# A change to a kernel

A Trainium2 kernel in raw Bass. Each change is traced through the code before it is run; then its result is given, and at the end why.

## The inputs

The reference program's inputs, by name, type and shape:

~~~text
L0_attn_u: float32 [4, 2048, 512]
L0_attn_W_omega: float32 [64, 512]
L0_attn_b_omega: float32 [64]
L0_attn_W_zeta: float32 [64, 512]
L0_attn_b_zeta: float32 [64]
L0_attn_W_B: float32 [128, 512]
L0_attn_b_B: float32 [128]
L0_attn_C: float32 [512, 128]
L0_attn_D_mat: float32 [512, 512]
L0_ffn_W_r: float32 [512, 512]
L0_ffn_W_k: float32 [512, 512]
L0_ffn_W_v: float32 [512, 512]
L0_ffn_mu_r: float32 [512]
L0_ffn_mu_k: float32 [512]
L0_c: float32 [4, 512]
L0_wmod: float32 [512, 3072]
~~~

## The kernel

This version passes the check below. Parts that the changes do not touch are left out, as marked.

~~~python
from contextlib import ExitStack
import numpy as np
import concourse.bass as bass
from concourse import mybir
F32 = mybir.dt.float32
F32R = mybir.dt.float32r
ALU = mybir.AluOpType
ACT = mybir.ActivationFunctionType
B, T, D, M = 4, 2048, 512, 64
P = 128
KC = D // P
CHUNK, UNIT, HALF = 512, 256, 256
CPB = T // CHUNK
UPB = T // UNIT
NCHUNK, NUNIT = B * CPB, B * UPB
TPU, TPC = UNIT // P, CHUNK // P
TOP = 4
DT, OMEGA_MIN, OMEGA_MAX, EPS, GATE_MIN = 0.01, 1e-4, 100.0, 1e-5, 0.25
EXP_CAP = 1e30
A_K, A_R, B_K, B_R, FIRST_K, FIRST_R, SHIFT, NTAB = 0, 4, 8, 12, 16, 20, 24, 28
STEP_ZETA, STEP_OMEGA, STEP_RECIPROCAL = 1, 3, 5
STEP_PREFIX = STEP_RECIPROCAL + 11 + 4 * (TOP - 1) + 5 * ((HALF >> TOP).bit_length() - 1)
STEP_ROOTS = STEP_PREFIX + 6
STEPS = STEP_ROOTS + 2 * (TOP - 1) + 5
EDGES = 2 + 3 * (UPB - 1)
WARM = (20, 8)
def build(nc, d):
    ctx = ExitStack()
    with ctx:
        def sb(name, shape, dt=F32):
            return ctx.enter_context(nc.sbuf_tensor(name, shape, dt))
        def sem(name):
            return ctx.enter_context(nc.semaphore(name))
# ... lines 34 to 52 left out
        gate_a = sb("gate_a", [P, D])
        gate_b = sb("gate_b", [P, D])
        minus_half = sb("minus_half", [P, TPC])
        x_in = sb("x_in", [P, TPC, D])
        gate_cols = sb("gate_cols", [P, 3, 2, B * D // P])
        sum1 = sb("sum1", [P, TPC])
        norm_bias1 = sb("norm_bias1", [P, TPC])
        neg_mean1 = sb("neg_mean1", [P, TPC])
        sq1 = sb("sq1", [P, TPC])
        var1 = sb("var1", [P, TPC])
        bn_parts = sb("bn_parts", [P, TPC, 6])
        bn = sb("bn", [P, TPC, 2])
        square_out1 = sb("square_out1", [P, 2, D], mybir.dt.bfloat16)
        square_out2 = sb("square_out2", [P, 2, D], mybir.dt.bfloat16)
        rstd1 = sb("rstd1", [P, TPC])
        h_full = sb("h_full", [P, KC, CHUNK])
        h = [[sb(f"h_{n}{i}", [P, KC, CHUNK], F32R) for n in ("hi", "lo")] for i in range(2)]
        x2 = sb("x2", [P, 4, TPU, D])
        sum2 = sb("sum2", [P, 2, TPU])
        neg_mean2 = sb("neg_mean2", [P, 2, TPU])
        sq2 = sb("sq2", [P, 2, TPU])
# ... lines 74 to 78 left out
        with nc.sbuf_tensor("stage_mix", [P, 2, KC, D], F32) as stage_mix:
            pass
        mixs = [[sb(f"mix_{n}_{w}", [P, KC, UNIT], F32R) for w in ("hi", "lo")] for n in "kr"]
        with nc.sbuf_tensor("stage_kk", [P, KC, D], F32) as stage_kk:
            pass
        kks = [sb(f"kk_{m}", [P, KC, UNIT], F32R) for m in ("hi", "lo")]
        with nc.sbuf_tensor("stage_out", [P, KC, D], F32) as stage_out:
            pass
        xn2 = sb("xn2", [P, TPU, D])
        rt = sb("rt", [P, TPU, D])
# ... lines 89 to 104 left out
        STAGE = {"sa": x2_a, "ca": x2_b, "proj": kk[:, :, :].rearrange("p a (c t) -> p (a c) t", c=2),
                 "wd": stage_out, "wc": xs, "ga": x2_a, "gb": mix_place, "cb": stage_mix[:, 1], "sb": mix_place,
                 "wk": stage_mix[:, 0], "wr": x2_b, "wv": stage_kk}
        def banks(name):
            return ctx.enter_context(nc.psum_tensor(name, [P, 2, 512], F32))
        ps_kr, ps_tv, ps_pt, ps_cd = banks("ps_kr"), banks("ps_tv"), banks("ps_pt"), banks("ps_cd")
# ... lines 111 to 133 left out
        s_xin = sem("s_xin")
        s_sum1 = sem("s_sum1")
        s_mean1 = sem("s_mean1")
        s_sq1 = sem("s_sq1")
        s_var1 = sem("s_var1")
        s_rstd1 = sem("s_rstd1")
        s_norm_bias1 = sem("s_norm_bias1")
        s_xn1 = sem("s_xn1")
        s_t1 = sem("s_t1")
        s_h = sem("s_h")
        s_h_hi, s_h_lo = sem("s_h_hi"), sem("s_h_lo")
        s_p = sem("s_p")
        s_pev = sem("s_pev")
        s_wexp = sem("s_wexp")
        s_softln = sem("s_softln")
# ... lines 149 to 154 left out
        s_cd = sem("s_cd")
        s_gated = sem("s_gated")
        s_x2 = sem("s_x2")
        s_mean2, s_sq2, s_var2 = sem("s_mean2"), sem("s_sq2"), sem("s_var2")
# ... lines 159 to 169 left out
        s_rt = sem("s_rt")
        s_rv = sem("s_rv")
        s_rvg = sem("s_rvg")
        s_out = sem("s_out")
        s_stored = sem("s_stored")
        x_rows = d["x"].rearrange("(q i p) n -> q p i n", p=P, i=TPC)
        x_units = d["x"].rearrange("(u i p) n -> u p i n", p=P, i=TPU)
        out_units = d["out"].rearrange("(u i p) n -> u p i n", p=P, i=TPU)
        rows = d["gate_rows"]
        rows_spread = rows.rearrange("g b (q n) -> g (b q) n", n=B * D // P)
        def mod_piece(v):
            return d["wmod"][:, v * D:(v + 1) * D].rearrange("(k p) n -> p k n", p=P)
        def weight_piece(name):
            return d[name].rearrange("(k p) n -> p k n", p=P)
        f0_rows = f0[0:B, :, :, :].rearrange("p q i t -> p q (i t)")
        ROW = {"sa": f0_rows[:, 0, :], "ca": f0_rows[:, 1, :], "cb": f0_rows[:, 1, :], "sb": rt[0:B, 0, :]}
        MOD_PART = {"sa": 0, "ca": 1, "ga": 2, "sb": 3, "cb": 4, "gb": 5}
        WEIGHTS = {"proj": proj, "wd": wd, "wc": wc, "wk": wk, "wr": wr, "wv": wv}
        def h_done(q, k):
            return q * KC + k + 1 - (2 if q else 0)
        block = ctx.enter_context(nc.Block())
        @block.sync
        def _(sp):
            def x0_half(i):
                sp.dma_start(x_in[:, 2 * i:2 * i + 2, :], x_rows[0][:, 2 * i:2 * i + 2, :]).then_inc(s_x0[i], 16)
            def mod_in(what):
                sp.dma_start(STAGE[what][:, :, :], mod_piece(MOD_PART[what])).then_inc(s_in[what], 16)
            def weight_in(what):
                sp.dma_start(STAGE[what][:, :, :], weight_piece(what)).then_inc(s_in[what], 16)
# ... lines 199 to 211 left out
            sp.dma_start(xs[:, :], d["wc"]).then_inc(s_in["wc"], 16)
            sp.wait_ge(s_t1, KC)
            sp.dma_start(x_in[:, :, :], x_rows[1]).then_inc(s_xin, 16)
            mod_in("cb")
            sp.wait_ge(s_mod["gb"], 1)
# ... lines 217 to 224 left out
            for u in range(2):
                sp.dma_start(x2[:, u], x_units[u]).then_inc(s_x2in[u], 16)
            sp.wait_ge(s_rows, 32)
            for g in range(2):
# ... lines 229 to 233 left out
            sp.wait_ge(s_rows, 64)
            sp.dma_start(gate_a[:, :], rows[0, 0:1, :].partition_broadcast(P)).then_inc(s_gate_a, 16)
            sp.dma_start(gate_b[:, :], rows[1, 0:1, :].partition_broadcast(P)).then_inc(s_gate_b, 16)
            sp.wait_ge(s_t1, 2 * KC)
            sp.dma_start(x_in[:, :, :], x_rows[2]).then_inc(s_xin, 16)
            sp.wait_ge(s_weight_hi["wr"], 1)
            sp.wait_ge(s_weight_lo["wr"], 1)
            sp.dma_start(x2[:, 2], x_units[2]).then_inc(s_x2in[2], 16)
            sp.wait_ge(s_t1, 3 * KC)
            sp.dma_start(x_in[:, :, :], x_rows[3]).then_inc(s_xin, 16)
            sp.sem_inc(s_stored, 16)
            for u in range(NUNIT):
                b, s = u // UPB, u % UPB
                if s == 6 and b + 1 < B:
                    sp.wait_ge(s_gated, (b + 1) * (UPB * TPU))
                    sp.dma_start(gate_a[:, :], rows[0, b + 1:b + 2, :].partition_broadcast(P)).then_inc(s_gate_a, 16)
                if u + 3 < NUNIT:
                    sp.wait_ge(s_stored, u * 16 + 16)
                    sp.dma_start(x2[:, (u + 3) % 4], x_units[u + 3]).then_inc(s_x2in[(u + 3) % 4], 16)
                if s % 2 == 1 and u // 2 + 4 < NCHUNK:
                    q = u // 2 + 4
                    sp.wait_ge(s_t1, q * KC)
                    sp.dma_start(x_in[:, :, :], x_rows[q]).then_inc(s_xin, 16)
                sp.wait_ge(s_out, u * TPU + 2 * TPU)
                sp.dma_start(out_units[u], x2[:, u % 4]).then_inc(s_stored, 16)
                if s + 1 == UPB and b + 1 < B:
                    sp.dma_start(gate_b[:, :], rows[1, b + 1:b + 2, :].partition_broadcast(P)).then_inc(s_gate_b, 16)
            sp.wait_ge(s_stored, 16 * (NUNIT + 1))
        @block.tensor
        def _(pe):
            def product(out, act, weight, acc0=True, acc1=True, last=None, passes=((0, 0), (0, 1), (1, 0))):
                n = len(act[0])
                mm = None
                for a, w in passes:
                    if (a, w) == passes[2] and last is not None:
                        pe.wait_ge(*last)
                    for k in range(n):
                        mm = pe.matmul(out, act[a][k], weight[w][k],
                                       start=acc0 and a == 0 and w == 0 and k == 0,
                                       stop=acc1 and (a, w) == passes[2] and k == n - 1)
                return mm
            def t1_blocks(q, ks):
                for k in ks:
                    for i in range(TPC):
                        mm = pe.transpose(ps_pt[:, k % 2, i * P:(i + 1) * P],
                                          x_in[:, i, k * P:(k + 1) * P], ident[:, :])
                    mm.then_inc(s_t1, 1)
            def projections(q):
                h_q = h[q % 2]
                pe.wait_ge(s_h_hi, q * KC + KC)
                pe.wait_ge(s_h_lo, q * KC + KC)
                for m in range(2):
                    product(ps_pt[:, m, :],
                            [[proj[w][:, k, m * P:(m + 1) * P] for k in range(KC)] for w in range(2)],
                            [[h_q[w][:, k, :] for k in range(KC)] for w in range(2)]).then_inc(s_p, 1)
            def h_part(u, banks, tiles=range(TPU)):
                h_q, at = h[(u // 2) % 2], (u % 2) * UNIT
                for i in tiles:
                    t = slice(at + i * P, at + (i + 1) * P)
                    product(banks[:, i, :], [[h_q[w][:, k, t] for k in range(KC)] for w in range(2)],
                            [[wd[w][:, k, :] for k in range(KC)] for w in range(2)], acc1=False)
            def states_part(u, banks, tiles=range(TPU)):
                for i in tiles:
                    t = slice((u % 2) * UNIT + i * P, (u % 2) * UNIT + (i + 1) * P)
                    product(banks[:, i, :], [[xss[w][:, t]] for w in range(2)],
                            [[wc[w][:, :]] for w in range(2)], acc0=False).then_inc(s_cd, 1)
            def t2_blocks(u):
                pe.wait_ge(s_xn2, u * TPU + TPU)
                for k in range(KC):
                    for i in range(TPU):
                        at = (k % 2) * UNIT + i * P
                        mm = pe.transpose(ps_tv[:, k // 2, at:at + P], xn2[:, i, k * P:(k + 1) * P],
                                          ident[:, :])
                    mm.then_inc(s_t2, 1)
            def keep_busy(bank, count):
                for _ in range(count):
                    pe.matmul(bank, warm[:, 0:P], warm[:, :], start=True, stop=True)
            def row_to_columns(what, bank):
                pe.wait_ge(s_row_of[what], 1)
                for k in range(KC):
                    mm = pe.transpose(bank[:, k * B:(k + 1) * B], ROW[what][:, k * P:(k + 1) * P], ident[0:B, 0:B])
                mm.then_inc(s_cols[what], 1)
            def modulation(what, row):
                pe.wait_ge(s_in[what], 16)
                for k in range(KC):
                    mm = pe.matmul(row, silu_c[:, k, :], STAGE[what][:, k, :], start=(k == 0), stop=(k == KC - 1))
                mm.then_inc(s_mod[what], 1)
            def rest_transposed_in(q):
                for k in (2, 3):
                    pe.wait_ge(s_h, h_done(q, k - 2))
                    t1_blocks(q, (k,))
            def transposed_at_once(q, banks, ks=range(KC)):
                for k in ks:
                    for i in range(TPC):
                        mm = pe.transpose(banks[k // 2][:, k % 2, i * P:(i + 1) * P],
                                          x_in[:, i, k * P:(k + 1) * P], ident[:, :])
                    mm.then_inc(s_t1, 1)
            def first_projections(q):
                pe.wait_ge(s_h_hi, q * KC + KC)
                for m in range(2):
                    product(ps_pt[:, m, :],
                            [[proj[w][:, k, m * P:(m + 1) * P] for k in range(KC)] for w in range(2)],
                            [[h[q][w][:, k, :] for k in range(KC)] for w in range(2)],
                            last=(s_h_lo, q * KC + KC), passes=((0, 0), (1, 0), (0, 1))).then_inc(s_p, 1)
# ... lines 338 to 357 left out
            modulation("sb", ps_kr[0:B, 1, :])
            pe.wait_ge(s_pev, 1)
            pe.wait_ge(s_f0, 1)
            pe.wait_ge(s_xn1, 2)
# ... lines 362 to 381 left out
            def k_product(u):
                pe.wait_ge(s_mix_hi[0], u * 2 + 2)
                pe.wait_ge(s_mix_lo[0], u * 2 + 2)
                pe.wait_ge(s_rt, u * TPU + TPU)
                if u == 0:
                    pe.wait_ge(s_weight_lo["wk"], 2)
                for m in range(KC):
                    mm = product(ps_kr[:, m // 2, (m % 2) * UNIT:(m % 2 + 1) * UNIT],
                                 [[wk[w][:, k, m * P:(m + 1) * P] for k in range(KC)] for w in range(2)],
                                 [[mixs[0][w][:, k, :] for k in range(KC)] for w in range(2)])
                    if m % 2:
                        mm.then_inc(s_k, 1)
            def r_product(u):
                pe.wait_ge(s_mix_hi[1], u * 2 + 2)
                pe.wait_ge(s_mix_lo[1], u * 2 + 2)
                pe.wait_ge(s_relu, u * 2 + 2)
                if u == 0:
                    pe.wait_ge(s_weight_lo["wr"], 1)
                for i in range(TPU):
                    product(ps_kr[:, i, :],
                            [[mixs[1][w][:, k, i * P:(i + 1) * P] for k in range(KC)] for w in range(2)],
                            [[wr[w][:, k, :] for k in range(KC)] for w in range(2)]).then_inc(s_r, 1)
            def v_product(u):
                pe.wait_ge(s_kk_hi, u * 2 + 2)
                pe.wait_ge(s_kk_lo, u * 2 + 2)
                if u == 0:
                    pe.wait_ge(s_weight_lo["wv"], 1)
                if u + 1 < NUNIT and u != 1:
                    pe.wait_ge(s_mix, u * 2 * KC + 4 * KC)
                else:
                    pe.wait_ge(s_rv, u * TPU + TPU)
                for i in range(TPU):
                    product(ps_tv[:, i, :],
                            [[kks[w][:, k, i * P:(i + 1) * P] for k in range(KC)] for w in range(2)],
                            [[wv[w][:, k, :] for k in range(KC)] for w in range(2)]).then_inc(s_v, 1)
            def cd_product(u):
                pe.wait_ge(s_gated, u * TPU)
                h_part(u, ps_cd)
                pe.wait_ge(s_xs_hi, u // 2 + 1)
                pe.wait_ge(s_xs_lo, u // 2 + 1)
                states_part(u, ps_cd)
            def t1_first_half(q):
                pe.wait_ge(s_xn1, q + 1)
                pe.wait_ge(s_pev, q)
                t1_blocks(q, (0, 1))
            def transposed_mixes_in(u):
                pe.wait_ge(s_rv, u * TPU)
                t2_blocks(u)
            pe.wait_ge(s_gated, 2 * TPU)
            k_product(0)
            transposed_mixes_in(1)
            r_product(0)
# ... lines 434 to 450 left out
            for u in range(2, NUNIT):
                q = u // 2
                k_product(u)
                if u + 1 < NUNIT:
                    transposed_mixes_in(u + 1)
                if u % 2 == 0:
                    if q + 2 < NCHUNK:
                        projections(q + 2)
                    r_product(u)
                    if u + 2 < NUNIT:
                        cd_product(u + 2)
                else:
                    if u + 2 < NUNIT:
                        cd_product(u + 2)
                    if q + 3 < NCHUNK:
                        t1_first_half(q + 3)
                    r_product(u)
                    if q + 3 < NCHUNK:
                        rest_transposed_in(q + 3)
                v_product(u)
        @block.scalar
        def _(act):
            def sums1(q):
                act.wait_ge(s_xin, q * 16)
                for i in range(TPC):
                    act.activation(x_in[:, i, :], x_in[:, i, :], ACT.Identity, accum_out=sum1[:, i:i + 1])\
                       .then_inc(s_sum1, 1)
                act.wait_ge(s_sum1, q * TPC)
                act.activation(neg_mean1[:, :], sum1[:, :], ACT.Identity, scale=-1.0 / D).then_inc(s_mean1, 1)
            def squares(x, neg_mean, scratch, out, count, s_sq):
                for i in range(out.shape[1]):
                    if count + i >= 2:
                        act.wait_ge(s_sq, count + i - 1)
                    act.activation(scratch[:, i % 2, :], x[:, i, :], ACT.Square, bias=neg_mean[:, i:i + 1],
                                   accum_out=out[:, i:i + 1]).then_inc(s_sq, 1)
            def squares1(q):
                act.wait_ge(s_mean1, q + 1)
                squares(x_in, neg_mean1, square_out1, sq1, q * TPC, s_sq1)
            def statistics2(u):
                act.wait_ge(s_x2, u * TPU + TPU)
                act.activation(neg_mean2[:, u % 2, :], sum2[:, u % 2, :], ACT.Identity, scale=-1.0 / D)\
                   .then_inc(s_mean2, 1)
                act.wait_ge(s_mean2, u + 1)
                squares(x2[:, u % 4], neg_mean2[:, u % 2], square_out2, sq2[:, u % 2], u * TPU, s_sq2)
            def normalise1(q, tiles=range(TPC)):
                act.wait_ge(s_norm_bias1, q + 1)
                for i in tiles:
                    mm = act.activation(x_in[:, i, :], x_in[:, i, :], ACT.Identity, bias=norm_bias1[:, i:i + 1],
                                        scale=rstd1[:, i:i + 1])
                mm.then_inc(s_xn1, 1)
            def h_blocks(q, ks):
                if q % CPB == 0:
                    act.wait_ge(s_cur_h, q // CPB + 1)
                if q:
                    act.wait_ge(s_h_lo, q * KC)
                for k in ks:
                    act.wait_ge(s_t1, q * KC + k + 1)
                    src = ps_tv if q == 1 and k >= 2 else ps_pt
                    act.activation(h_full[:, k, :], src[:, k % 2, :], ACT.Identity,
                                   bias=cur_h[:, KC + k:KC + k + 1], scale=cur_h[:, k:k + 1]).then_inc(s_h, 1)
            def h_high(q, ks):
                if q >= 2:
                    act.wait_ge(s_cd, q * TPC - TPC)
                for k in ks:
                    if q == 0 and k >= 2:
                        act.wait_ge(s_h_rest, k - 1)
                    else:
                        act.wait_ge(s_h, h_done(q, k))
                    act.activation(h[q % 2][0][:, k, :], h_full[:, k, :], ACT.Identity).then_inc(s_h_hi, 1)
            def angles_first():
                lower, upper = slice(0, M), slice(M, 2 * M)
# ... lines 522 to 530 left out
                for to, cols in halves:
                    mm = act.activation(om_pos[to, :], ps_pt[lower, 0, cols], ACT.Relu, bias=scan_bias[lower, 0:1])
                mm.then_inc(s_pev, 1)
                act.wait_ge(s_wexp, 1)
                act.activation(om_exp[:, :], om_exp[:, :], ACT.Ln, bias=1.0).then_inc(s_softln, 1)
            lower, upper = slice(0, M), slice(M, 2 * M)
            halves = [(slice(n * M, n * M + M), slice(n * HALF, (n + 1) * HALF)) for n in range(2)]
            def omega_out(q):
                act.wait_ge(s_rec, (q - 1) * STEPS + STEP_RECIPROCAL)
                act.wait_ge(s_p, q * 2 + 1)
                for to, cols in halves:
                    act.activation(om_pos[to, :], ps_pt[lower, 0, cols], ACT.Relu, bias=scan_bias[lower, 0:1])
                    act.activation(om_exp[to, :], ps_pt[lower, 0, cols], ACT.Abs, bias=scan_bias[lower, 0:1])
            def zeta_and_b_out(q):
                for to, cols in halves:
                    act.activation(ze[to, :], ps_pt[upper, 0, cols], ACT.Exp, bias=scan_bias[upper, 1:2])
                act.wait_ge(s_p, q * 2 + 2)
                if q == 1:
                    act.wait_ge(s_cols["cb"], 1)
                for to, cols in halves:
                    act.activation(f0[to, q % 2, 0, :], ps_pt[lower, 1, cols], ACT.Identity,
                                   bias=scan_bias[lower, 2:3])
                    mm = act.activation(f0[to, q % 2, 1, :], ps_pt[upper, 1, cols], ACT.Identity,
                                        bias=y_bias[upper, :], scale=1.0 / DT)
                mm.then_inc(s_pev, 1)
            def projections_out(q):
                omega_out(q)
                zeta_and_b_out(q)
            def softplus_parts(q):
                act.wait_ge(s_pev, q + 1)
                act.activation(om_exp[:, :], om_exp[:, :], ACT.Exp, scale=-1.0).then_inc(s_wexp, 1)
                act.wait_ge(s_wexp, q + 1)
                act.activation(om_exp[:, :], om_exp[:, :], ACT.Ln, bias=1.0).then_inc(s_softln, 1)
            def squared_angle(q):
                act.wait_ge(s_rec, q * STEPS + STEP_OMEGA)
                act.activation(hh[:, :], om_pos[:, :], ACT.Square, scale=DT).then_inc(s_hh, 1)
            def states_out_first():
                for half in range(2):
                    frm, cols = slice(half * M, half * M + M), slice(half * HALF, (half + 1) * HALF)
                    if half == 0:
                        act.wait_ge(s_rec, STEPS)
                        act.wait_ge(s_weight_lo["wc"], 1)
                    act.activation(xs[0:M, cols], state[frm, 0, 1:HALF + 1], ACT.Identity)
                    act.activation(xs[M:2 * M, cols], state[frm, 1, 1:HALF + 1], ACT.Identity, scale=DT)\
                       .then_inc((s_xs_first, s_xs)[half], 1)
                    act.wait_ge((s_xs_first, s_xs)[half], 1)
                    act.activation(xss[0][:, cols], xs[:, cols], ACT.Identity)\
                       .then_inc((s_xs_first_hi, s_xs_hi)[half], 1)
# ... lines 579 to 608 left out
            def mix_high(u, n):
                if u:
                    act.wait_ge((s_k, s_r)[n], u * 2)
                elif n == 0:
                    act.wait_ge(s_weight_lo["wk"], 2)
                for j in range(2):
                    act.wait_ge(s_mix, u * 2 * KC + KC * j + 2 * n + 2)
                    act.activation(mixs[n][0][:, 2 * j:2 * j + 2, :], mix[n][:, 2 * j:2 * j + 2, :], ACT.Identity)\
                       .then_inc(s_mix_hi[n], 1)
            def relu(u):
                if u:
                    act.wait_ge(s_kk_lo, u * 2)
                for i in range(2):
                    act.wait_ge(s_k, u * 2 + i + 1)
                    act.activation(kk[:, i, :], ps_kr[:, i, :], ACT.Relu).then_inc(s_relu, 1)
            def relu_squared(u):
                for i in range(2):
                    act.wait_ge(s_relu, u * 2 + i + 1)
                    act.activation(kk[:, i, :], kk[:, i, :], ACT.Square).then_inc(s_kk, 1)
                if u:
                    act.wait_ge(s_v, u * TPU)
                else:
                    act.wait_ge(s_weight_lo["wv"], 1)
                for i in range(2):
                    act.wait_ge(s_kk, u * 2 + i + 1)
                    act.activation(kks[0][:, 2 * i:2 * i + 2, :], kk[:, i, :].rearrange("p (c t) -> p c t", c=2),
                                   ACT.Identity).then_inc(s_kk_hi, 1)
            def tanh(u):
                act.wait_ge(s_out, u * TPU + TPU)
                for i in range(TPU):
                    act.wait_ge(s_r, u * TPU + i + 1)
                    act.activation(rt[:, i, :], ps_kr[:, i, :], ACT.Tanh, scale=0.5).then_inc(s_rt, 1)
            def weight_high(what):
                act.wait_ge(s_in[what], 48 if what == "proj" else 16)
                hi = WEIGHTS[what][0]
                src = STAGE[what]
                if what == "wc":
                    act.activation(hi[:, :], src[:, :], ACT.Identity).then_inc(s_weight_hi[what], 1)
                else:
                    act.activation(hi[:, :, :], src[:, :, :], ACT.Identity).then_inc(s_weight_hi[what], 1)
            def mod_row_out(what, row):
                act.wait_ge(s_mod[what], 1)
                if what == "cb":
                    act.wait_ge(s_cols["ca"], 1)
                if what == "sb":
                    act.wait_ge(s_weight_lo["wd"], 1)
                act.activation(ROW[what], row, ACT.Identity).then_inc(s_row_of[what], 1)
            def row_out(what, row, place):
                act.wait_ge(s_mod[what], 1)
                act.wait_ge(s_weight_lo["proj"], 1)
                act.activation(place, row, ACT.Identity).then_inc(s_row, 1)
            act.sem_inc(s_rt, TPU)
            act.wait_ge(s_c, 16)
            act.activation(silu_c[:, :, :], c_in[:, :, :], ACT.Exp, scale=-1.0).then_inc(s_silu, 1)
            act.wait_ge(s_const, 48)
            act.activation(y_bias[:, :], scan_bias[:, 3:4], ACT.Identity, scale=1.0 / DT).then_inc(s_y_bias, 1)
            mod_row_out("sa", ps_tv[0:B, 0, :])
            normalise1(0, (0, 1))
# ... lines 667 to 720 left out
            shifted(2)
            mix_high(2, 0)
            mix_high(2, 1)
            h_blocks(3, (2, 3))
            h_high(3, (2, 3))
            statistics2(3)
            for u in range(2, NUNIT):
                q = u // 2
                next_mix, next_cd, next_t1 = u + 1 < NUNIT, u + 2 < NUNIT, q + 3 < NCHUNK
                relu(u)
                if next_mix:
                    shifted(u + 1)
                if u % 2 == 0:
# ... lines 734 to 741 left out
                    if q + 2 < NCHUNK:
                        projections_out(q + 2)
                        softplus_parts(q + 2)
                        squared_angle(q + 2)
                    if next_cd:
                        statistics2(u + 2)
                    if next_t1:
                        normalise1(q + 3)
                else:
                    relu_squared(u)
                    if next_mix:
                        mix_high(u + 1, 0)
                    if next_t1:
                        h_blocks(q + 3, (0, 1))
                        h_high(q + 3, (0, 1))
                    if next_cd:
                        statistics2(u + 2)
                    if next_mix:
                        mix_high(u + 1, 1)
# ... lines 761 to 765 left out
        def _(dve):
            def low(out, full, high, s_low):
                dve.tensor_tensor(out, full, high.bitcast(F32), ALU.subtract).then_inc(s_low, 1)
            def h_low(q, ks):
                for k in ks:
                    dve.wait_ge(s_h_hi, q * KC + k + 1)
                    low(h[q % 2][1][:, k, :], h_full[:, k, :], h[q % 2][0][:, k, :], s_h_lo)
                    yield
            def states_low(q):
                dve.wait_ge(s_xs_hi, q + 1)
                low(xss[1][:, :], xs[:, :], xss[0][:, :], s_xs_lo)
                yield
            def mix_low(u, n):
                for j in range(2):
                    k = slice(2 * j, 2 * j + 2)
                    dve.wait_ge(s_mix_hi[n], u * 2 + j + 1)
                    low(mixs[n][1][:, k, :], mix[n][:, k, :], mixs[n][0][:, k, :], s_mix_lo[n])
                    yield
            def k_low(u):
                for i in range(2):
                    dve.wait_ge(s_kk_hi, u * 2 + i + 1)
                    k = slice(2 * i, 2 * i + 2)
                    low(kks[1][:, k, :], kk[:, i, :].rearrange("p (c t) -> p c t", c=2), kks[0][:, k, :], s_kk_lo)
                    yield
            def new_columns(b, table, cur, s_cur):
                dve.tensor_copy(cur[:, :], table[:, b, :]).then_inc(s_cur, 1)
            def mixes(u):
                b, s = u // UPB, u % UPB
                at = b * EDGES + (0 if s == 0 else 2 + 3 * (s - 1))
                n_edges = 2 if s == 0 else 3
                if s == 0:
                    dve.wait_ge(s_cur_m, b + 1)
                if u:
                    for n in range(2):
                        dve.wait_ge(s_mix_hi[n], u * 2)
                        dve.wait_ge(s_mix_lo[n], u * 2)
                cols = mix_full[:, :, :, 0]
                def both(at):
                    return cur_m[:, at:at + 2 * KC].rearrange("p (n k) -> p n k", n=2)
                if s == 0:
                    dve.tensor_copy(cols, both(FIRST_K)).then_inc(s_edge, 1)
                else:
                    dve.wait_ge(s_edge, at)
                    dve.tensor_tensor(cols, last_n[:, :].unsqueeze(1).broadcast_to([P, 2, KC]), both(B_K), ALU.mult)\
                       .then_inc(s_edge, 1)
                    yield
                    dve.wait_ge(s_edge, at + 1)
                    dve.tensor_tensor(cols, cols, cur_m[:, SHIFT:SHIFT + KC].unsqueeze(1).broadcast_to([P, 2, KC]),
                                      ALU.add).then_inc(s_edge, 1)
                yield
                dve.wait_ge(s_edge, at + n_edges - 1)
                for j in range(2):
                    dve.wait_ge(s_prev, u * 2 + j + 1)
                    if j == 1:
                        dve.tensor_copy(last_n[:, :],
                                        ps_tv[:, :, :].rearrange("p a (c t) -> p (a c) t", c=2)[:, :, UNIT - 1])\
                           .then_inc(s_edge, 1)
                        yield
                    for n, alpha in ((0, A_K), (1, A_R)):
                        for c in range(2):
                            k = 2 * j + c
                            dve.scalar_tensor_tensor(mix[n][:, k, :], ps_tv[:, j, c * UNIT:(c + 1) * UNIT],
                                                     cur_m[:, alpha + k:alpha + k + 1], mix[n][:, k, :],
                                                     ALU.mult, ALU.add).then_inc(s_mix, 1)
                            yield
            def residual(u, banks=ps_cd, gated=xn2):
                b, r = u // UPB, u % 4
                if u % UPB == 0:
# ... lines 834 to 836 left out
                for i in range(TPU):
                    dve.wait_ge(s_cd, u * TPU + i + 1)
                    dve.tensor_tensor(gated[:, i, :], banks[:, i, :], gate_a[:, :], ALU.mult).then_inc(s_gated, 1)
                    yield
# ... lines 841 to 846 left out
            def normalise2(u):
                dve.wait_ge(s_rstd2, u + 1)
                for i in range(TPU):
                    dve.tensor_scalar(xn2[:, i, :], x2[:, u % 4, i, :], neg_mean2[:, u % 2, i:i + 1],
                                      rstd2[:, u % 2, i:i + 1], ALU.add, ALU.mult).then_inc(s_xn2, 1)
                    yield
            def statistics1(q):
                dve.wait_ge(s_xin, q * 16)
                dve.wait_ge(s_norm_bias1, q)
                done = (q - 2) * TPC
                for i in range(TPC):
                    dve.bn_stats(bn_parts[:, i, :], x_in[:, i, :]).then_inc(s_bn, 1)
                    yield
                for i in range(TPC):
                    dve.wait_ge(s_bn, done + i + 1)
                    dve.bn_aggr(bn[:, i, :], bn_parts[:, i, :]).then_inc(s_sq1, 1)
                    yield
                dve.wait_ge(s_sq1, q * TPC + TPC)
                dve.tensor_scalar(neg_mean1[:, :], bn[:, :, 0], -1.0, None, ALU.mult).then_inc(s_mean1, 1)
                yield
            def gated_tanh(u):
                if u % UPB == 0:
                    dve.wait_ge(s_gate_b, u // UPB * 16 + 16)
                for i in range(TPU):
                    dve.wait_ge(s_rt, u * TPU + TPU + i + 1)
                    dve.scalar_tensor_tensor(rt[:, i, :], rt[:, i, :], 1.0, gate_b[:, :], ALU.add, ALU.mult)\
                       .then_inc(s_rvg, 1)
                    yield
            def read_out(u):
                for i in range(TPU):
                    dve.wait_ge(s_v, u * TPU + i + 1)
                    dve.wait_ge(s_rvg, u * TPU + i + 1)
                    dve.tensor_tensor(rt[:, i, :], ps_tv[:, i, :], rt[:, i, :], ALU.mult).then_inc(s_rv, 1)
                    yield
            def add_out(u):
                for i in range(TPU):
                    dve.wait_ge(s_rv, u * TPU + TPU + i + 1)
                    dve.tensor_tensor(x2[:, u % 4, i, :], x2[:, u % 4, i, :], rt[:, i, :], ALU.add).then_inc(s_out, 1)
                    yield
            def tmp(t, *shape):
                n = int(np.prod(shape))
                if len(shape) == 3:
                    return t[:, 0:n].rearrange("p (a b c) -> p a b c", a=shape[0], b=shape[1])
                return t[:, 0:n].rearrange("p (a b) -> p a b", a=shape[0])
            def recurrence(q):
                base, s, f = q * STEPS, q % CPB, f0[:, q % 2]
                def after(n):
                    dve.wait_ge(s_rec, base + n)
                dve.wait_ge(s_pev, q + 1)
                dve.tensor_scalar(ze[:, :], ze[:, :], EXP_CAP, 1.0, ALU.min, ALU.add).then_inc(s_rec, 1)
                yield
# ... lines 898 to 1047 left out
            def run(*steps):
                for g in steps:
                    for _ in g:
                        pass
            def take(steps, count):
                for _ in range(count):
                    next(steps, None)
            def beside(steps, main, per):
                for _ in main:
                    take(steps, per)
            prep = [0]
            def then(ins):
                prep[0] += 1
                ins.then_inc(s_prep, 1)
            def after_prep():
                dve.wait_ge(s_prep, prep[0])
            def columns(what, bank, out, add, s_read):
                dve.wait_ge(s_cols[what], 1)
                src = bank[:, 0:KC * B].rearrange("p (k b) -> p b k", k=KC)
                dve.tensor_scalar(out, src, add, None, ALU.add).then_inc(s_read, 1)
# ... lines 1068 to 1109 left out
            def half_low(what, half):
                dve.wait_ge(s_weight_hi[what], 1)
                (hi, lo), k = WEIGHTS[what], slice(2 * half, 2 * half + 2)
                low(lo[:, k, :], STAGE[what][:, k, :], hi[:, k, :], s_weight_lo[what])
            def weight_low(what):
                dve.wait_ge(s_weight_hi[what], 1)
                hi, lo = WEIGHTS[what]
                src = STAGE[what]
                if what == "wc":
                    low(lo[:, :], src[:, :], hi[:, :], s_weight_lo[what])
                else:
                    low(lo[:, :, :], src[:, :, :], hi[:, :, :], s_weight_lo[what])
# ... lines 1122 to 1213 left out
            for u in range(2, NUNIT):
# ... lines 1215 to 1217 left out
                    new_columns(b + 1, tab_m, cur_m, s_cur_m)
                if u % 2 == 0:
                    if u > 2:
                        beside(rec, read_out(u - 1), 2)
                        beside(rec, add_out(u - 1), 2)
                    if next_t1:
                        beside(rec, statistics1(q + 3), 1)
                    if next_mix:
                        beside(rec, mixes(u + 1), 1)
                    beside(rec, k_low(u), 2)
                    run(rec)
                    rec = recurrence(q + 2) if q + 2 < NCHUNK else iter(())
                    if next_mix:
# ... lines 1231 to 1270 left out
        def _(pool):
            def rstd_of(sq, var, rstd, index, s_sq, s_var, s_rstd):
                n = sq.shape[1]
                pool.wait_ge(s_sq, index * n + n)
                pool.tensor_scalar(var[:, :], sq[:, :], 1.0 / D, EPS, ALU.mult, ALU.add).then_inc(s_var, 1)
                pool.wait_ge(s_var, index + 1)
                pool.tensor_tensor(rstd[:, :], var[:, :], minus_half[:, 0:n], ALU.pow).then_inc(s_rstd, 1)
            def rstd1_of(q):
                if 1 <= q <= 2:
                    rstd_of(sq1, var1, rstd1, q, s_sq1, s_var1, s_rstd1)
                else:
                    pool.wait_ge(s_sq1, q * TPC + TPC)
                    pool.tensor_scalar(var1[:, :], bn[:, :, 1], 1.0, EPS, ALU.mult, ALU.add).then_inc(s_var1, 1)
                    pool.wait_ge(s_var1, q + 1)
                    pool.tensor_tensor(rstd1[:, :], var1[:, :], minus_half[:, :], ALU.pow).then_inc(s_rstd1, 1)
                pool.wait_ge(s_rstd1, q + 1)
                pool.wait_ge(s_mean1, q + 1)
                pool.tensor_tensor(norm_bias1[:, :], neg_mean1[:, :], rstd1[:, :], ALU.mult).then_inc(s_norm_bias1, 1)
            def rstd2_of(u):
                rstd_of(sq2[:, u % 2], var2[:, u % 2], rstd2[:, u % 2], u, s_sq2, s_var2, s_rstd2)
            pool.memset(minus_half[:, :], -0.5).then_inc(s_pool_const, 1)
            pool.wait_ge(s_pool_const, 1)
            rstd1_of(0)
            rstd1_of(1)
            rstd2_of(0)
            rstd2_of(1)
            rstd1_of(2)
            rstd1_of(3)
            rstd2_of(2)
            rstd2_of(3)
            for u in range(2, NUNIT):
                q = u // 2
                if u % 2 == 0 and q + 3 < NCHUNK:
                    rstd1_of(q + 3)
                if u + 2 < NUNIT:
                    rstd2_of(u + 2)
def kernel(**inputs):
    import concourse.bacc as bacc
    from concourse.bass_utils import run_bass_kernel_spmd
    def a(name):
        return np.asarray(inputs["L0_" + name])
    def t(w):
        return np.ascontiguousarray(w.T)
    b_b = a("attn_b_B")
    arrays = {
        "x": a("attn_u").reshape(B * T, D),
        "c": np.ascontiguousarray(a("c").T.reshape(KC, P, B).transpose(1, 0, 2)),
        "ident": np.eye(P, dtype=np.float32),
        "scan_bias": np.ascontiguousarray(np.stack(
            [np.tile(v, 2) for v in (a("attn_b_omega"), a("attn_b_zeta"), b_b[:M], b_b[M:])], axis=1)),
        "mu": np.ascontiguousarray(np.stack(
            [a("ffn_mu_r").reshape(KC, P).T, a("ffn_mu_k").reshape(KC, P).T], axis=1)),
        "wmod": a("wmod"),
        "w_omega": t(a("attn_W_omega")), "w_zeta": t(a("attn_W_zeta")), "w_b": t(a("attn_W_B")),
        "wd": t(a("attn_D_mat")), "wc": t(a("attn_C")),
        "wk": t(a("ffn_W_k")), "wr": t(a("ffn_W_r")), "wv": t(a("ffn_W_v")),
    }
    arrays = {k: np.ascontiguousarray(v) for k, v in arrays.items()}
    nc = bacc.Bacc("TRN2", target_bir_lowering=False, num_devices=1, dynamic_dma_scratch_size=1024)
    dram = {k: nc.dram_tensor(f"in_{k}", v.shape, F32, kind="ExternalInput").ap() for k, v in arrays.items()}
    dram["gate_rows"] = nc.dram_tensor("gate_rows", [2, B, D], F32, kind="Internal").ap()
    dram["out"] = nc.dram_tensor("out", [B * T, D], F32, kind="ExternalOutput").ap()
    build(nc, dram)
    r = run_bass_kernel_spmd(nc, [{f"in_{k}": v for k, v in arrays.items()}], core_ids=[0])
    return np.asarray(r.results[0]["out"]).reshape(B, T, D)
~~~

## The check

Each version is built for the chip and then run in the instruction-level simulator with its race detector on. The run must end, and the outputs must be finite and agree with the reference within bounds. A version can fail by a data race, a semaphore race, a deadlock, NaN or inf, wrong values, a read of memory that it has not written, or a refusal by the build. The simulator fills memory that was never written with NaN and refuses most reads of bytes that still belong to an earlier tile. The race detector takes semaphore waits and drains, with what follows from them, as order. Queue order serves between TensorE's matmuls and transposes, except in the row-tile case below; on another engine it does not order a compute instruction's write after an earlier compute instruction's read, whatever the distance. It also counts as data races, when nothing orders them, two engines on one PSUM bank and 32-partition quadrant, reads included; two matmuls from different row tiles of one tiling mode into one bank and quadrant; and two Pool instructions in which different Q7 cores both read or both write the same 16 partitions, the cores being counted from each operand's start partition. A wait on an engine's compute instruction covers its earlier compute instructions. Most reads of SBUF or PSUM bytes last written under another tensor's name are refused, padding included.

## Change 1, to the kernel above

~~~diff
--- before.py
+++ after.py
@@ -23,6 +23,7 @@
 STEP_ROOTS = STEP_PREFIX + 6
 STEPS = STEP_ROOTS + 2 * (TOP - 1) + 5
 EDGES = 2 + 3 * (UPB - 1)
+WIDE = 4
 WARM = (20, 8)
 def build(nc, d):
     ctx = ExitStack()
@@ -56,15 +57,14 @@
         x_in = sb("x_in", [P, TPC, D])
         gate_cols = sb("gate_cols", [P, 3, 2, B * D // P])
         sum1 = sb("sum1", [P, TPC])
-        norm_bias1 = sb("norm_bias1", [P, TPC])
         neg_mean1 = sb("neg_mean1", [P, TPC])
         sq1 = sb("sq1", [P, TPC])
         var1 = sb("var1", [P, TPC])
         bn_parts = sb("bn_parts", [P, TPC, 6])
         bn = sb("bn", [P, TPC, 2])
-        square_out1 = sb("square_out1", [P, 2, D], mybir.dt.bfloat16)
-        square_out2 = sb("square_out2", [P, 2, D], mybir.dt.bfloat16)
-        rstd1 = sb("rstd1", [P, TPC])
+        ln_cols = sb("ln_cols", [P, 2, TPC])
+        rstd1, norm_bias1 = ln_cols[:, 0], ln_cols[:, 1]
+        ln_wide = sb("ln_wide", [P, 2, CHUNK])
         h_full = sb("h_full", [P, KC, CHUNK])
         h = [[sb(f"h_{n}{i}", [P, KC, CHUNK], F32R) for n in ("hi", "lo")] for i in range(2)]
         x2 = sb("x2", [P, 4, TPU, D])
@@ -139,6 +139,7 @@
         s_rstd1 = sem("s_rstd1")
         s_norm_bias1 = sem("s_norm_bias1")
         s_xn1 = sem("s_xn1")
+        s_ln_out, s_ln_wide, s_xt, s_z = sem("s_ln_out"), sem("s_ln_wide"), sem("s_xt"), sem("s_z")
         s_t1 = sem("s_t1")
         s_h = sem("s_h")
         s_h_hi, s_h_lo = sem("s_h_hi"), sem("s_h_lo")
@@ -173,6 +174,10 @@
         s_out = sem("s_out")
         s_stored = sem("s_stored")
         x_rows = d["x"].rearrange("(q i p) n -> q p i n", p=P, i=TPC)
+        x_spread = d["x"].rearrange("(q p i) n -> q p i n", p=P, i=TPC)
+        xt_chunks = d["xt"].rearrange("(k p) (q t) -> q p k t", p=P, t=CHUNK)
+        ln_rows = d["ln_rows"]
+        ln_spread = ln_rows.rearrange("e n (p i) -> e p n i", i=TPC)
         x_units = d["x"].rearrange("(u i p) n -> u p i n", p=P, i=TPU)
         out_units = d["out"].rearrange("(u i p) n -> u p i n", p=P, i=TPU)
         rows = d["gate_rows"]
@@ -242,6 +247,17 @@
             sp.wait_ge(s_t1, 3 * KC)
             sp.dma_start(x_in[:, :, :], x_rows[3]).then_inc(s_xin, 16)
             sp.sem_inc(s_stored, 16)
+            def ln_out(q):
+                sp.wait_ge(s_norm_bias1, q + 1)
+                sp.dma_start(ln_spread[q % 2], ln_cols[:, :, :]).then_inc(s_ln_out, 16)
+            def ln_in(q):
+                sp.wait_ge(s_ln_out, (q - WIDE + 1) * 16)
+                if q > WIDE:
+                    sp.wait_ge(s_z, (q - WIDE) * 4)
+                sp.dma_start(ln_wide[:, :, :], ln_rows[q % 2:q % 2 + 1].partition_broadcast(P)).then_inc(s_ln_wide, 16)
+            def xt_in(q):
+                sp.wait_ge(s_h_lo, q * KC)
+                sp.dma_start(h_full[:, :, :], xt_chunks[q]).then_inc(s_xt, 16)
             for u in range(NUNIT):
                 b, s = u // UPB, u % UPB
                 if s == 6 and b + 1 < B:
@@ -250,10 +266,19 @@
                 if u + 3 < NUNIT:
                     sp.wait_ge(s_stored, u * 16 + 16)
                     sp.dma_start(x2[:, (u + 3) % 4], x_units[u + 3]).then_inc(s_x2in[(u + 3) % 4], 16)
-                if s % 2 == 1 and u // 2 + 4 < NCHUNK:
-                    q = u // 2 + 4
-                    sp.wait_ge(s_t1, q * KC)
-                    sp.dma_start(x_in[:, :, :], x_rows[q]).then_inc(s_xin, 16)
+                if u == 1:
+                    sp.wait_ge(s_t1, WIDE * KC)
+                    sp.dma_start(x_in[:, :, :], x_spread[WIDE]).then_inc(s_xin, 16)
+                if u % 2 == 0 and WIDE <= u // 2 + 3 < NCHUNK:
+                    if u // 2 + 3 == WIDE:
+                        ln_out(WIDE)
+                    xt_in(u // 2 + 3)
+                    ln_in(u // 2 + 3)
+                    if u // 2 + 4 < NCHUNK:
+                        sp.wait_ge(s_sq1, (u // 2 + 4) * TPC)
+                        sp.dma_start(x_in[:, :, :], x_spread[u // 2 + 4]).then_inc(s_xin, 16)
+                if u % 2 == 1 and WIDE < u // 2 + 4 < NCHUNK:
+                    ln_out(u // 2 + 4)
                 sp.wait_ge(s_out, u * TPU + 2 * TPU)
                 sp.dma_start(out_units[u], x2[:, u % 4]).then_inc(s_stored, 16)
                 if s + 1 == UPB and b + 1 < B:
@@ -424,6 +449,10 @@
                 pe.wait_ge(s_xn1, q + 1)
                 pe.wait_ge(s_pev, q)
                 t1_blocks(q, (0, 1))
+            def projections_in(q):
+                if q >= WIDE:
+                    pe.wait_ge(s_pev, q)
+                projections(q)
             def transposed_mixes_in(u):
                 pe.wait_ge(s_rv, u * TPU)
                 t2_blocks(u)
@@ -455,43 +484,44 @@
                     transposed_mixes_in(u + 1)
                 if u % 2 == 0:
                     if q + 2 < NCHUNK:
-                        projections(q + 2)
+                        projections_in(q + 2)
                     r_product(u)
                     if u + 2 < NUNIT:
                         cd_product(u + 2)
                 else:
                     if u + 2 < NUNIT:
                         cd_product(u + 2)
-                    if q + 3 < NCHUNK:
-                        t1_first_half(q + 3)
                     r_product(u)
-                    if q + 3 < NCHUNK:
-                        rest_transposed_in(q + 3)
                 v_product(u)
         @block.scalar
         def _(act):
             def sums1(q):
                 act.wait_ge(s_xin, q * 16)
+                if q > WIDE:
+                    act.wait_ge(s_norm_bias1, q)
                 for i in range(TPC):
                     act.activation(x_in[:, i, :], x_in[:, i, :], ACT.Identity, accum_out=sum1[:, i:i + 1])\
                        .then_inc(s_sum1, 1)
                 act.wait_ge(s_sum1, q * TPC)
                 act.activation(neg_mean1[:, :], sum1[:, :], ACT.Identity, scale=-1.0 / D).then_inc(s_mean1, 1)
-            def squares(x, neg_mean, scratch, out, count, s_sq):
+            def squares(x, neg_mean, spare, out, s_sq):
                 for i in range(out.shape[1]):
-                    if count + i >= 2:
-                        act.wait_ge(s_sq, count + i - 1)
-                    act.activation(scratch[:, i % 2, :], x[:, i, :], ACT.Square, bias=neg_mean[:, i:i + 1],
+                    act.activation(spare[:, i, :], x[:, i, :], ACT.Square, bias=neg_mean[:, i:i + 1],
                                    accum_out=out[:, i:i + 1]).then_inc(s_sq, 1)
             def squares1(q):
                 act.wait_ge(s_mean1, q + 1)
-                squares(x_in, neg_mean1, square_out1, sq1, q * TPC, s_sq1)
+                if q >= WIDE:
+                    spare = x_in
+                else:
+                    act.wait_ge(s_cd, (q - 1) * TPC)
+                    spare = h[q % 2][0]
+                squares(x_in, neg_mean1, spare, sq1, s_sq1)
             def statistics2(u):
                 act.wait_ge(s_x2, u * TPU + TPU)
                 act.activation(neg_mean2[:, u % 2, :], sum2[:, u % 2, :], ACT.Identity, scale=-1.0 / D)\
                    .then_inc(s_mean2, 1)
                 act.wait_ge(s_mean2, u + 1)
-                squares(x2[:, u % 4], neg_mean2[:, u % 2], square_out2, sq2[:, u % 2], u * TPU, s_sq2)
+                squares(x2[:, u % 4], neg_mean2[:, u % 2], rt if u == 1 else xn2, sq2[:, u % 2], s_sq2)
             def normalise1(q, tiles=range(TPC)):
                 act.wait_ge(s_norm_bias1, q + 1)
                 for i in tiles:
@@ -501,12 +531,16 @@
             def h_blocks(q, ks):
                 if q % CPB == 0:
                     act.wait_ge(s_cur_h, q // CPB + 1)
-                if q:
+                if q and q < WIDE:
                     act.wait_ge(s_h_lo, q * KC)
                 for k in ks:
-                    act.wait_ge(s_t1, q * KC + k + 1)
-                    src = ps_tv if q == 1 and k >= 2 else ps_pt
-                    act.activation(h_full[:, k, :], src[:, k % 2, :], ACT.Identity,
+                    if q >= WIDE:
+                        act.wait_ge(s_z, (q - WIDE) * 4 + 3 + k // 2)
+                        src = h_full[:, k, :]
+                    else:
+                        act.wait_ge(s_t1, q * KC + k + 1)
+                        src = (ps_tv if q == 1 and k >= 2 else ps_pt)[:, k % 2, :]
+                    act.activation(h_full[:, k, :], src, ACT.Identity,
                                    bias=cur_h[:, KC + k:KC + k + 1], scale=cur_h[:, k:k + 1]).then_inc(s_h, 1)
             def h_high(q, ks):
                 if q >= 2:
@@ -724,6 +758,8 @@
             h_blocks(3, (2, 3))
             h_high(3, (2, 3))
             statistics2(3)
+            sums1(4)
+            squares1(4)
             for u in range(2, NUNIT):
                 q = u // 2
                 next_mix, next_cd, next_t1 = u + 1 < NUNIT, u + 2 < NUNIT, q + 3 < NCHUNK
@@ -745,12 +781,14 @@
                         squared_angle(q + 2)
                     if next_cd:
                         statistics2(u + 2)
-                    if next_t1:
-                        normalise1(q + 3)
+                    if q + 4 < NCHUNK:
+                        sums1(q + 4)
                 else:
                     relu_squared(u)
                     if next_mix:
                         mix_high(u + 1, 0)
+                    if q + 4 < NCHUNK:
+                        squares1(q + 4)
                     if next_t1:
                         h_blocks(q + 3, (0, 1))
                         h_high(q + 3, (0, 1))
@@ -864,6 +902,18 @@
                 dve.wait_ge(s_sq1, q * TPC + TPC)
                 dve.tensor_scalar(neg_mean1[:, :], bn[:, :, 0], -1.0, None, ALU.mult).then_inc(s_mean1, 1)
                 yield
+            def normalised(q):
+                dve.wait_ge(s_xt, (q - WIDE + 1) * 16)
+                dve.wait_ge(s_ln_wide, (q - WIDE + 1) * 16)
+                for n, op in ((0, ALU.mult), (1, ALU.add)):
+                    for j in range(2):
+                        k = slice(2 * j, 2 * j + 2)
+                        if n:
+                            dve.wait_ge(s_z, (q - WIDE) * 4 + j + 1)
+                        dve.tensor_tensor(h_full[:, k, :], h_full[:, k, :],
+                                          ln_wide[:, n, :].unsqueeze(1).broadcast_to([P, 2, CHUNK]), op)\
+                           .then_inc(s_z, 1)
+                        yield
             def gated_tanh(u):
                 if u % UPB == 0:
                     dve.wait_ge(s_gate_b, u // UPB * 16 + 16)
@@ -1221,7 +1271,7 @@
                         beside(rec, read_out(u - 1), 2)
                         beside(rec, add_out(u - 1), 2)
                     if next_t1:
-                        beside(rec, statistics1(q + 3), 1)
+                        beside(rec, normalised(q + 3), 1)
                     if next_mix:
                         beside(rec, mixes(u + 1), 1)
                     beside(rec, k_low(u), 2)
@@ -1276,7 +1326,9 @@
                 pool.wait_ge(s_var, index + 1)
                 pool.tensor_tensor(rstd[:, :], var[:, :], minus_half[:, 0:n], ALU.pow).then_inc(s_rstd, 1)
             def rstd1_of(q):
-                if 1 <= q <= 2:
+                if q > WIDE:
+                    pool.wait_ge(s_ln_out, (q - WIDE) * 16)
+                if q != 0 and q != 3:
                     rstd_of(sq1, var1, rstd1, q, s_sq1, s_var1, s_rstd1)
                 else:
                     pool.wait_ge(s_sq1, q * TPC + TPC)
@@ -1298,10 +1350,11 @@
             rstd1_of(3)
             rstd2_of(2)
             rstd2_of(3)
+            rstd1_of(4)
             for u in range(2, NUNIT):
                 q = u // 2
-                if u % 2 == 0 and q + 3 < NCHUNK:
-                    rstd1_of(q + 3)
+                if u % 2 == 1 and q + 4 < NCHUNK:
+                    rstd1_of(q + 4)
                 if u + 2 < NUNIT:
                     rstd2_of(u + 2)
 def kernel(**inputs):
@@ -1314,6 +1367,7 @@
     b_b = a("attn_b_B")
     arrays = {
         "x": a("attn_u").reshape(B * T, D),
+        "xt": np.ascontiguousarray(a("attn_u").reshape(B * T, D).T),
         "c": np.ascontiguousarray(a("c").T.reshape(KC, P, B).transpose(1, 0, 2)),
         "ident": np.eye(P, dtype=np.float32),
         "scan_bias": np.ascontiguousarray(np.stack(
@@ -1329,6 +1383,7 @@
     nc = bacc.Bacc("TRN2", target_bir_lowering=False, num_devices=1, dynamic_dma_scratch_size=1024)
     dram = {k: nc.dram_tensor(f"in_{k}", v.shape, F32, kind="ExternalInput").ap() for k, v in arrays.items()}
     dram["gate_rows"] = nc.dram_tensor("gate_rows", [2, B, D], F32, kind="Internal").ap()
+    dram["ln_rows"] = nc.dram_tensor("ln_rows", [2, 2, CHUNK], F32, kind="Internal").ap()
     dram["out"] = nc.dram_tensor("out", [B * T, D], F32, kind="ExternalOutput").ap()
     build(nc, dram)
     r = run_bass_kernel_spmd(nc, [{f"in_{k}": v for k, v in arrays.items()}], core_ids=[0])
~~~

### Trace

1. The hunks, in order.
 - `WIDE = 4`: a constant.
 - Buffers: `norm_bias1`, `rstd1`, `square_out1` and `square_out2` go. `ln_cols` [P,2,4] (with `rstd1` and `norm_bias1` as views) and `ln_wide` [P,2,512] come.
 - Semaphores: `s_ln_out`, `s_ln_wide`, `s_xt`, `s_z`.
 - DRAM views: `x_spread`, `xt_chunks`, `ln_rows`, `ln_spread`.
 - SP: `ln_out`, `ln_in`, `xt_in`, and new placement of the `x_in` loads for chunks 4 and up.
 - PE: `projections_in`. The loop's `t1_first_half` and `rest_transposed_in` calls are removed.
 - ACT: `sums1` gets a wait. `squares` writes into `x_in`, `h`, `rt` or `xn2`. `h_blocks` reads `h_full` for q >= 4. `sums1(4)` and `squares1(4)` come before the loop, q+4 inside it.
 - DVE: `normalised` replaces `statistics1` in the loop.
 - Pool: a wider `sq1` branch, a wait on `s_ln_out`, and `rstd1_of(4)` moved ahead of the loop.
 - Host: `xt` and the internal `ln_rows`.

2. Space. Removed per partition: 16 + 16 + 2048 + 2048 = 4128 bytes. Added: 32 + 4096 = 4128 bytes. The sum is unchanged.

3. Layout. `x_spread` puts token 4p+i of the chunk in `x_in[p, i]`, so `ln_cols[p, n, i]` belongs to token 4p+i, and "e n (p i) -> e p n i" writes it in token order. `xt_chunks` gives `h_full[p, k, t]` feature 128k+p, the layout that the transposes gave. `rstd1` is n = 0 (multiply) and `norm_bias1` n = 1 (add), which gives x*rstd - mean*rstd. The values agree.

4. `normalised` and `h_blocks` at q = 4. The multiplies bring `s_z` to 1 and 2; the adds wait for 1 and 2 and bring it to 3 and 4. `act.wait_ge(s_z, (q - WIDE) * 4 + 3 + k // 2)` waits for 3 at k = 0,1 and 4 at k = 2,3. At q = 15 the base is 44 and the last value 48. Each read follows its write.

5. Are `ln_rows` and `ln_wide` reused too early? `ln_in(5)` waits `s_z` >= 4, so chunk 4's reads of `ln_wide` are over. `ln_out(6)` reuses row 0 at u = 5; SP ran `ln_in(5)` at u = 4, and its `s_z` wait covers `normalised(4)`, which waited for `ln_in(4)` to land. Pool's `rstd1_of(5)` waits `s_ln_out` >= 16 before it rewrites `ln_cols`. `s_ln_out` and `s_ln_wide` each have one transfer in flight, as the Trainium skill's DMA page asks. Closed.

6. `xt_in(4)` waits `s_h_lo` >= 16, after DVE's last read of `h_full` for chunk 3. That in turn waited for ACT's high parts. The `s_h_lo` wait that ACT lost for q >= 4 is replaced by the `s_xt`, `s_z` chain.

7. The squares' new scratch. For q = 2 it is `h[0][0]`, after `s_cd` >= 4, when the products of chunk 0 are done; PE's earlier projections are covered. For q = 1 it is `h[1][0]`, unused until then. The later `h_high` writes of these buffers follow `s_h`, `s_t1`, `s_xn1`, `s_norm_bias1` and so `s_sq1`. In `statistics2(u)` for u >= 4, `xn2` is written after `s_x2`, which follows `residual(u)`; that needs `s_cd` from `cd_product(u)`, issued after `t2_blocks(u-1)`. `normalise2(u)` rewrites it only after `s_rstd2`, behind `s_sq2`. The `residual` call for u = 1 is left out, so that its gated buffer is `rt` is not settled here.

8. Do the counts in `sums1` hold at q = 4? The function increments `s_sum1` once per tile, then runs `act.wait_ge(s_sum1, q * TPC)`. At q = 1: four increments, waits for 4. At q = 2: eight in all, waits for 8. So chunk 0 contributes none; had it added 4, the wait for 4 at q = 1 would not cover that chunk's own sums.

9. Does chunk 3 contribute? The old Pool code takes the `sq1` branch only for `1 <= q <= 2` and reads `bn` for q = 3; the new code keeps this with `q != 0 and q != 3`. `bn` is filled by DVE: `statistics1` increments `s_bn`, `s_sq1` and `s_mean1`, never `s_sum1`. Its `done = (q - 2) * TPC` gives 4 at q = 3 and 8 at q = 4, which fits exactly chunks 0 and 3 on DVE. If ACT also ran `sums1(3)`, `s_mean1` would be raised twice for that chunk and the `q + 1` waits would no longer mean their own chunk. The call sites for chunks 0 to 3 are left out, but these printed counts fix them: `s_sum1` stands at 8 before `sums1(4)`.

10. `sums1(4)` by hand. ACT waits `s_xin` >= 64: loads 1, 2 and 3 give 48, and SP at u = 1 loads `x_spread[WIDE]` after `s_t1` >= 16, giving 64. The guard `q > WIDE` is false. Four activations raise `s_sum1` from 8 to 12. Then ACT waits for `s_sum1` >= 4 * 4 = 16. The only printed increment is inside `sums1`, and the next call is `sums1(5)`, later in the same ACT stream behind this wait. Nothing on another engine can supply the missing 4.

11. What hangs on it: ACT never writes `neg_mean1`, so `s_mean1` stays at 4 and `squares1(4)` is never reached. ACT does not enter its loop, so `relu(2)` never runs; PE stops in `r_product(2)` at `s_relu` >= 6, or earlier. Pool stops in `rstd1_of(4)` at `s_sq1` >= 20. SP waits in `ln_out(4)` for `s_norm_bias1` >= 5, or earlier for `s_out`. No engine recovers.

12. The remaining places. `projections_in(4)` waits `s_pev` >= 4, which replaces the wait lost with `t1_first_half`, so `ps_pt` has been read before it is rewritten. `x_in` for chunk 5 waits `s_sq1` >= 20, after all squares of chunk 4. `rstd1_of(4)` writes `ln_cols` after `s_sq1` >= 20, which descends from `s_t1` >= 16 and thus from `normalise1(3)`. The broadcast operand in `tensor_tensor` has step 0 in a free dimension and starts at partition 0, as does `h_full`. None of these shows a fault.

13. Weighing. The race candidates that can be traced close on semaphores. The wait in `sums1(4)` is certain on every schedule: 12 available, 16 demanded, and no other source. The forecast is that the run stops with ACT at `act.wait_ge(s_sum1, q * TPC)` for q = 4, before its steady loop. The doubt that remains is a left-out increment of `s_sum1` or an earlier fault in the left-out prologue.

Verdict before the run: it deadlocks (chance of passing: 4 in 100).

### Result

The version deadlocked.

~~~text
DeadlockException: Deadlock detected!
simulate(): machine quiescent with 51 timeline(s) still parked — deadlock:
  core 0 I-1041: parked on SemWait { wait: SyncWait { sync_type: semaphore, id: 213, ant_name: Some("s_relu"), wait_mode: sem_ge_imm, wait_value: Some(6), wait_reg: None }, receive_overhead_ns: 29 }
  core 0 I-1058: parked on DeviceAcq
~~~

## Trying a fix

Step 10 found this fault. Step 11 ties it to the message: `s_relu` at 6 is PE in `r_product(2)`, waiting for `relu(2)`, which ACT never reaches behind its wait for 16 on `s_sum1`. The cut message does not show ACT's own line.

~~~diff
--- before.py
+++ after.py
@@ -503,5 +503,5 @@
                     act.activation(x_in[:, i, :], x_in[:, i, :], ACT.Identity, accum_out=sum1[:, i:i + 1])\
                        .then_inc(s_sum1, 1)
-                act.wait_ge(s_sum1, q * TPC)
+                act.wait_ge(s_sum1, (q if q < WIDE else q - 1) * TPC)
                 act.activation(neg_mean1[:, :], sum1[:, :], ACT.Identity, scale=-1.0 / D).then_inc(s_mean1, 1)
             def squares(x, neg_mean, spare, out, s_sq):
~~~

The waits become 4, 8, 12 for chunks 1, 2, 4, then 16 for chunk 5 and 56 for chunk 15, each exactly the count after that chunk's own four sums. Nothing else reads `s_sum1`, and no buffer changes. The steady loop now runs for the first time, so a race among `ln_cols`, `ln_wide`, `h_full` and `xn2` that the deadlock hid may show, above all through left-out lines. The printed handshakes close, which weighs towards a pass. Chance of passing: 72 in 100.

The patched version passed the check.

The run confirms the count of 12 before ACT's loop and the handshakes behind it; the patched version was not run on a chip. The patch cures the fault: each wait covers its own chunk's four sums, and nothing of the change is given up. An `act.sem_inc(s_sum1, TPC)` before `sums1(4)` would also do. "The steady loop now runs for the first time" is false for PE, which had already reached `r_product(2)` in its loop.

## Why change 1 failed

The deciding rule, from the code, is that a `wait_ge` passes only once its semaphore has reached the value asked for. Before the change the line was safe because `sums1` served only chunks 1 and 2, where `q * TPC` equals the true total. A chip would hang too, since the Trainium skill's page "Debugging Trainium Hangs" lists unsatisfiable semaphore waits as a cause.

The trace in hindsight. The forecast was right. Step 10 decided it, on the totals of steps 8 and 9, and step 11 named the wait in which PE was found parked.

Step 9 inferred the left-out calls for chunks 0 to 3 from printed counts; the patched version's pass, with a wait for 12 at q = 4, bears them out. Step 7 left open whether `rt` is free at u = 1; the patched version keeps that line and passes, which settles it for the check.

To carry over. When a function that waits on a running semaphore total is called for new iterations, count the increments actually made by every earlier iteration, including those another engine handled without touching that semaphore.
